# A change to a kernel

A Trainium2 kernel in raw Bass. Each change is traced through the code before it is run; then its result is given, and at the end why.

## The inputs

From the reference program:

~~~python
kernel_name = 'mk_hybrid_d4_jaxref_r8_7088c0'
~~~

The reference program's inputs, by name, type and shape:

~~~text
L0_attn_a_x: float32 [4, 512, 128]
L0_attn_a_c_attn_w: float32 [384, 128]
L0_attn_a_c_attn_b: float32 [384]
L0_attn_a_q2l_w: float32 [32, 8]
L0_attn_a_q2l_b: float32 [32]
L0_attn_a_kv2l_w: float32 [32, 8]
L0_attn_a_kv2l_b: float32 [32]
L0_attn_a_l2o_w: float32 [8, 32]
L0_attn_a_l2o_b: float32 [8]
L0_attn_a_wqk_w: float32 [32, 32]
L0_attn_a_wqk_b: float32 [32]
L0_attn_a_cproj_w: float32 [128, 128]
L0_attn_a_cproj_b: float32 [128]
L0_attn_b_w_qkv: float32 [384, 128]
L0_attn_b_w_fc: float32 [128, 128]
L0_attn_b_b_fc: float32 [128]
L0_attn_b_gamma: float32 [128]
L0_attn_b_beta: float32 [128]
L0_ffn_Wg: float32 [128, 8]
L0_ffn_W1: float32 [8, 128, 176]
L0_ffn_W2: float32 [8, 128, 176]
L0_ffn_W3: float32 [8, 176, 128]
L0_ffn_Ws1: float32 [128, 352]
L0_ffn_Ws2: float32 [128, 352]
L0_ffn_Ws3: float32 [352, 128]
L1_attn_a_norm_w: float32 [128]
L1_attn_a_a: float32 [16, 64, 64]
L1_attn_a_b: float32 [16, 8, 64]
L1_attn_a_c: float32 [16, 64, 8]
L1_attn_a_skip: float32 [16, 8]
L1_attn_a_w_out: float32 [128, 128]
L1_attn_a_b_out: float32 [128]
L1_attn_b_Wqkv: float32 [384, 128]
L1_attn_b_bqkv: float32 [384]
L1_attn_b_Wproj: float32 [128, 128]
L1_attn_b_bproj: float32 [128]
L1_attn_b_scale: float32 []
L1_ffn_router_weight: float32 [16, 128]
L1_ffn_e_bias: float32 [16]
L1_ffn_gate_w: float32 [16, 64, 128]
L1_ffn_up_w: float32 [16, 64, 128]
L1_ffn_down_w: float32 [16, 128, 64]
L1_ffn_sh_gate_w: float32 [128, 128]
L1_ffn_sh_up_w: float32 [128, 128]
L1_ffn_sh_down_w: float32 [128, 128]
L2_attn_a_in_proj_w: float32 [512, 128]
L2_attn_a_conv_w: float32 [256, 4]
L2_attn_a_conv_b: float32 [256]
L2_attn_a_x_proj_w: float32 [96, 256]
L2_attn_a_dt_proj_w: float32 [256, 64]
L2_attn_a_dt_proj_b: float32 [256]
L2_attn_a_A_log: float32 [256, 16]
L2_attn_a_D: float32 [256]
L2_attn_a_out_proj_w: float32 [128, 256]
L2_attn_b_in_proj_w: float32 [512, 128]
L2_attn_b_conv_w: float32 [256, 4]
L2_attn_b_conv_b: float32 [256]
L2_attn_b_x1_proj_w: float32 [40, 256]
L2_attn_b_dt1_proj_w: float32 [256, 8]
L2_attn_b_dt1_proj_b: float32 [256]
L2_attn_b_A1_log: float32 [256, 16]
L2_attn_b_D1: float32 [256]
L2_attn_b_x2_proj_w: float32 [40, 256]
L2_attn_b_dt2_proj_w: float32 [256, 8]
L2_attn_b_dt2_proj_b: float32 [256]
L2_attn_b_A2_log: float32 [256, 16]
L2_attn_b_D2: float32 [256]
L2_attn_b_out_proj_w: float32 [128, 256]
L2_ffn_w1_w: float32 [512, 128]
L2_ffn_w1_s: float32 [512]
L2_ffn_w2_w: float32 [512, 128]
L2_ffn_w2_s: float32 [512]
L2_ffn_h1_w: float32 [512, 512]
L2_ffn_h1_s: float32 [512]
L2_ffn_h2_w: float32 [512, 512]
L2_ffn_h2_s: float32 [512]
L2_ffn_w3_w: float32 [128, 512]
L2_ffn_w3_s: float32 [128]
L3_attn_a_Wq: float32 [256, 128]
L3_attn_a_Wk: float32 [256, 128]
L3_attn_a_Wv: float32 [256, 128]
L3_attn_a_Wo: float32 [128, 256]
L3_attn_b_Wk: float32 [128, 128]
L3_attn_b_Wv: float32 [128, 128]
L3_attn_b_Wr: float32 [128, 128]
L3_attn_b_Wo: float32 [128, 128]
L3_attn_b_time_decay: float32 [128]
L3_attn_b_time_first: float32 [128]
L3_ffn_phi_w: float32 [2048, 128]
L3_ffn_phi_b: float32 [2048]
L3_ffn_expert_w: float32 [64, 128, 128]
L3_ffn_expert_b: float32 [64, 128]
~~~

## The kernel

This version passes the check below. Parts that the changes do not touch are left out, as marked.

~~~python
from contextlib import ExitStack, contextmanager
import numpy as np
import concourse.bass as bass
from concourse import mybir
F32 = mybir.dt.float32
BF16 = mybir.dt.bfloat16
F16 = mybir.dt.float16
U32 = mybir.dt.uint32
ALU = mybir.AluOpType
ACT = mybir.ActivationFunctionType
AX = mybir.AxisListType
P = 128
BATCH, TIME = 4, 512
TOKENS = BATCH * TIME
CHUNK = 512
CHUNKS = TOKENS // CHUNK
TILES = TOKENS // P
QT = CHUNK // P
MASKED = -1e30
LOWEST = -3e38
HIGHEST = 3e38
# ... lines 22 to 28 left out
def stage(g, semaphores):
# ... lines 30 to 32 left out
    with ExitStack() as ctx:
        def sb(name, shape, dtype=F32):
            return ctx.enter_context(nc.sbuf_tensor(f"{name}_{n}", shape, dtype))
# ... lines 36 to 45 left out
def fixed(tensor, j):
    return tensor[:, j * CHUNK:(j + 1) * CHUNK]
class InnerNorm:
    SEMAPHORES = "n_centred n_squared n_var n_logged n_rstd n_normed"
    def __init__(self, g, sems, centre, var, sq, rstd, arrived=None, raised=None):
        self.g, self.centre, self.var, self.sq, self.rstd, self.arrived, self.raised = g, centre, var, sq, rstd, arrived, raised
        self.centred, self.squared, self.var_ready, self.logged, self.rstd_ready, self.normed = sems
# ... lines 53 to 56 left out
        nc.tensor.matmul(self.centre[c], g.centre, fixed(g.resid, c), start=True, stop=True).then_inc(self.centred, 1)
    def mean_chunk(self, pe, c):
        nc, g = self.g.nc, self.g
        pe.wait_ge(self.squared, c + 1)
# ... lines 61 to 73 stand in the diff
            act.wait_ge(self.centred, c + 1)
            nc.scalar.activation(self.sq[:, c, :], self.centre[c], ACT.Square).then_inc(self.squared, 1)
        def invert(c):
            act.wait_ge(self.var_ready, c + 1)
            nc.scalar.activation(self.rstd[:, c, :], self.var[c % 2], ACT.Ln, bias=g.eps5).then_inc(self.logged, 1)
            act.wait_ge(self.logged, c + 1)
            nc.scalar.activation(self.rstd[:, c, :], self.rstd[:, c, :], ACT.Exp, scale=-0.5).then_inc(self.rstd_ready, 1)
        if first == 0:
            nc.scalar.preload_act_table_set("natural_log_exp_and_others")
        for c in range(first, last):
            if c == first:
                square(c)
            if c + 1 < last:
                square(c + 1)
            invert(c)
    def vector(self, dve, c):
        nc, g = self.g.nc, self.g
        dve.wait_ge(self.rstd_ready, c + 1)
        if self.raised:
            nc.vector.scalar_tensor_tensor(out=fixed(g.normed, c), in0=self.centre[c], scalar=self.raised, in1=self.rstd[:, c, :],
                                           op0=ALU.mult, op1=ALU.mult).then_inc(self.normed, 1)
        else:
            nc.vector.tensor_tensor(fixed(g.normed, c), self.centre[c], self.rstd[:, c, :], ALU.mult).then_inc(self.normed, 1)
def latent_attention(g):
    nc, bank, w = g.nc, g.bank, g.w["l0a"]
    HEADS, HD, LAT, GROUPS, STEP = 16, 8, 32, 4, 4
    ITEMS = STEP * QT
    TURNS = CHUNKS * GROUPS
    RING, VALUES, FIRST = 12, 3, 1
    SCALE = LAT ** -0.5
    PARTS_DMA = 12 * 16
    MAXIMA = slice(96, 96 + 2 * STEP)
    with stage(g, InnerNorm.SEMAPHORES + " table_cast qkv_ready qkv_kept lat_ready turned roped qk_ready x_kept q1_kept k1_kept rest_ready k2_kept q2_kept low_kept "
                  "vlat_ready vl_kept v2_ready v_kept stacked0 stacked1 cleared score_ready max_ready maxt_ready hi_kept m_placed "
                  "st_ready exp_ready weighed logged inv_ready y_kept out_ready resid_done biased bounced_k bounced_q rows_set "
                  "max_twice sums_kept den_ready choice_made trimmed") as (sb, sems):
        (qkv_ready, qkv_kept, lat_ready, turned, roped, qk_ready, x_kept, q1_kept, k1_kept, rest_ready, k2_kept, q2_kept, low_kept,
         vlat_ready, vl_kept, v2_ready, v_kept, stacked0, stacked1, cleared, score_ready, max_ready, maxt_ready, hi_kept, m_placed,
         st_ready, exp_ready, weighed, logged, inv_ready, y_kept, out_ready, resid_done, biased, bounced_k, bounced_q, rows_set,
# ... lines 113 to 139 left out
        norm = InnerNorm(g, sems[:6], bank[2:6], bank[0:2], pt[:, 0:CHUNKS, :], pt[:, CHUNKS:2 * CHUNKS, :], g.x_loaded)
# ... lines 141 to 151 left out
        with nc.Block() as block:
            @block.tensor
            def _(pe):
# ... lines 155 to 164 left out
                def latents(i, m):
# ... lines 166 to 169 left out
                    if i == 0 and m == 1:
                        pe.wait_ge(norm.logged, CHUNKS)
# ... lines 172 to 193 left out
                def values(m):
                    pe.wait_ge(vl_kept, m + 1)
                    for kt in range(QT):
                        mm = nc.tensor.matmul(value_bank(m)[:, kt * LAT:(kt + 1) * LAT], vl[:, kt * P:(kt + 1) * P], w["l2o"],
                                              start=True, stop=True)
                    mm.then_inc(v2_ready, 1)
# ... lines 200 to 330 left out
            def _(act):
# ... lines 332 to 364 left out
                def log_sum(m):
                    act.wait_ge(den_ready, m + 1)
                    after(act, y_kept, m)
                    nc.scalar.activation(inv[:, :], VSUM, ACT.Ln).then_inc(logged, 1)
                def invert(m):
                    act.wait_ge(logged, m + 1)
# ... lines 371 to 415 left out
            def _(pool):
# ... lines 417 to 431 left out
                for q in range(TURNS * QT):
                    kt, first = q % QT, q * STEP % RING
# ... lines 434 to 453 left out
            def _(dve):
# ... lines 455 to 470 left out
                def left(i, m):
# ... lines 472 to 474 left out
                    nc.vector.tensor_tensor(rest[:, i, :], (kr, x)[i][:, :], (kp, qp)[i][:, m % 2, 0, :], ALU.subtract).then_inc(rest_ready, 1)
                def third(i, m):
# ... lines 477 to 479 left out
                    nc.vector.tensor_tensor((kp, qp)[i][:, m % 2, 2, :], rest[:, i, :], (kp, qp)[i][:, m % 2, 1, :],
                                            ALU.subtract).then_inc(low_kept, 1)
# ... lines 482 to 499 left out
                def place_maxima(m):
                    dve.wait_ge(hi_kept, m + 1)
                    nc.vector.scalar_tensor_tensor(out=qs1[MAXIMA, m % GROUPS, :, :],
# ... lines 503 to 505 left out
                                                   op0=ALU.mult, op1=ALU.subtract).then_inc(m_placed, 1)
# ... lines 507 to 573 left out
def chosen(nc, link, sb, name, values, pick, width):
    top = sb(f"{name}_top", [P, TILES, 8])
    rest = sb(f"{name}_rest", [P, TILES, width])
    for t in range(TILES):
        last = nc.vector.max(top[:, t, :], values[:, t, :])
    link(last)
    link(nc.vector.memset(top[:, :, pick:8], HIGHEST))
    for t in range(TILES):
        last = nc.vector.match_replace(rest[:, t, :], top[:, t, :], values[:, t, :], HIGHEST)
    link(last)
    link(nc.vector.tensor_tensor(rest[:], rest[:], values, ALU.not_equal))
    return top, rest
# ... lines 586 to 591 left out
        dve.wait_ge(step, count[0])
    def skip():
        count[0] += 1
    return link, skip
# ... lines 596 to 605 stand in the diff
        act.wait_ge(step, 5)
        nc.scalar.activation(self.e[:], self.e[:], ACT.Exp).then_inc(step, 1)
    def vector(self, nc, dve, step, sb, scores, weights, between):
        link, skip = linked(dve, step, between)
        top, picked = chosen(nc, link, sb, "r_e", scores[:], 2, 8)
        den = sb("r_den", [P, TILES])
        wide = [P, TILES, 8]
        link(nc.vector.tensor_tensor(self.e[:], scores[:], top[:, :, 0:1].broadcast_to(wide), ALU.subtract))
        dve.wait_ge(step, 6)
        skip()
        link(nc.vector.tensor_tensor(picked[:], picked[:], self.e[:], ALU.mult))
        link(nc.vector.tensor_reduce(den[:], picked[:], AX.X, ALU.add))
        link(nc.vector.reciprocal(den[:], den[:]))
        return nc.vector.tensor_tensor(weights, picked[:], den[:].unsqueeze(2).broadcast_to(wide), ALU.mult)
# ... lines 620 to 629 stand in the diff
    def scalar(self, nc, act, step):
        pass
    def vector(self, nc, dve, step, sb, scores, weights, between):
        link, _ = linked(dve, step, between)
        wide = [P, TILES, 16]
        biased = sb("r_biased", wide)
        hi = sb("r_hi", [P, TILES, 4, 2])
        lo = sb("r_lo", [P, TILES, 4, 2])
        best = sb("r_best", [P, TILES, 4])
        next1 = sb("r_next1", [P, TILES, 4])
        next2 = sb("r_next2", [P, TILES, 4])
        group = sb("r_group", [P, TILES, 8])
        total = sb("r_total", [P, TILES])
        tt = nc.vector.tensor_tensor
        link(nc.vector.memset(group[:], LOWEST))
        link(tt(biased[:], scores[:], self.g.w["l1f"]["e_bias"].unsqueeze(1).broadcast_to(wide), ALU.add))
        pairs = biased[:].rearrange("p t (q a) -> p t q a", a=2)
        pair = lambda x: x[:].rearrange("p t q a -> p t (q a)")
        link(tt(pair(hi), pairs[:, :, :, 0], pairs[:, :, :, 1], ALU.max))
        link(tt(pair(lo), pairs[:, :, :, 0], pairs[:, :, :, 1], ALU.min))
        link(tt(best[:], hi[:, :, :, 0], hi[:, :, :, 1], ALU.max))
        link(tt(next1[:], hi[:, :, :, 0], hi[:, :, :, 1], ALU.min))
        link(tt(next2[:], lo[:, :, :, 0], lo[:, :, :, 1], ALU.max))
        link(tt(next1[:], next1[:], next2[:], ALU.max))
        link(tt(group[:, :, 0:4], best[:], next1[:], ALU.add))
        _, g1 = chosen(nc, link, sb, "r_g", group[:], 2, 8)
        quads = lambda x: x[:].rearrange("p t (q a) -> p t q a", a=4)
        link(tt(quads(biased), quads(biased), g1[:, :, 0:4].unsqueeze(3).broadcast_to([P, TILES, 4, 4]),
                ALU.mult))
        _, hot = chosen(nc, link, sb, "r_e", biased[:], 4, 16)
        link(tt(weights, scores[:], hot[:], ALU.mult))
        link(nc.vector.tensor_reduce(total[:], weights, AX.X, ALU.add))
        link(nc.vector.tensor_scalar(total[:], total[:], self.TINY, None, ALU.add))
        link(nc.vector.reciprocal(total[:], total[:]))
        link(nc.vector.tensor_scalar(total[:], total[:], self.SCALE, None, ALU.mult))
# ... lines 665 to 685 stand in the diff
        edges = [k * router.width for k in range(experts) if m * P < k * router.width < (m + 1) * P]
        cut = edges[0] if edges else m * P + P // 2
        return [(0, cut - m * P, m * P // router.width), (cut - m * P, P, cut // router.width)]
    def routed_before(i):
        return i // EACH * ROUTED + max(0, i % EACH - SHARED)
    with stage(g, InnerNorm.SEMAPHORES + " gate_ready up_ready gated product_done weighed down_done resid_done cleared logit_ready "
                  "score_kept step weight_ready turned turn_kept stored found_most x1_kept x_cut most_kept most_turned top_kept most_spread scaled "
                  "scales_ready hi_made raised lo_made " + " ".join(f"spread{k}" for k in range(SLOTS))) as (sb, sems):
        (gate_ready, up_ready, gated, product_done, weighed, down_done, resid_done, cleared, logit_ready, score_kept, step,
         weight_ready, turned, turn_kept, stored, found_most, x1_kept, x_cut, most_kept, most_turned, top_kept, most_spread, scaled,
         scales_ready, hi_made, raised, lo_made) = sems[6:33]
        spread_in = sems[33:]
        wide = nc.dram_tensor(f"f_wide_{g.count}", (CHUNKS, 32, CHUNK), F32).ap()
        gate = sb("f_gate", [P, 2, CHUNK])
        hid = sb("f_hid", [P, RING, CHUNK])
# ... lines 701 to 707 stand in the diff
        scores = sb("r_scores", [P, TILES, experts])
        weights = sb("r_weights", [P, TILES, 32])
        flat = sb("r_flat", [P, CHUNK])
        router.e = sb("r_exp", [P, TILES, 8])
        with nc.Block() as block:
            @block.tensor
# ... lines 714 to 720 stand in the diff
                    if i >= 2:
# ... lines 722 to 733 stand in the diff
                    nc.tensor.matmul(bank[i % 2 * 2], w["gate"][:, m * P:(m + 1) * P], fixed(g.normed, c),
                                     start=True, stop=True).then_inc(gate_ready, 1)
                    if i >= 2:
                        pe.wait_ge(product_done, i - 1)
                    nc.tensor.matmul(bank[i % 2 * 2 + 1], w["up"][:, m * P:(m + 1) * P], fixed(g.normed, c),
                                     start=True, stop=True).then_inc(up_ready, 1)
                def three_products(home, matrix, m, c):
                    nc.tensor.matmul(home, cut_of(0, matrix, m), fixed(x_parts[:, 0, :], c), start=True, stop=False)
                    nc.tensor.matmul(home, cut_of(0, matrix, m), fixed(x_parts[:, 1, :], c), start=False, stop=False)
# ... lines 743 to 749 stand in the diff
                    nc.tensor.matmul(LOGITS[:, CHUNK - P - 1:CHUNK - P], g.ones_row, top[:, :], start=True, stop=True).then_inc(most_spread, 1)
                def down(i):
                    c, k = i // EACH, i % EACH
                    m = order[k]
                    if k == 0 and c < 2:
                        pe.wait_ge(norm.logged, CHUNKS)
                    elif k == 0:
                        pe.wait_ge(resid_done, c - 1)
                    if k < SHARED:
                        pe.wait_ge(product_done, i + 1)
                    else:
                        pe.wait_ge(weighed, routed_before(i) + 1)
                    nc.tensor.matmul(bank[4 + c % 2], w["down"][:, m * P:(m + 1) * P], hid[:, i % RING, :],
                                     start=(k == 0), stop=(k == EACH - 1)).then_inc(down_done, 1)
                def logits():
                    for t in range(TILES):
                        if t % QT == 0:
                            pe.wait_ge(norm.normed, t // QT + 1)
                        mm = nc.tensor.matmul(LOGITS[:, t * experts:(t + 1) * experts], g.normed[:, t * P:(t + 1) * P],
                                              w["router"], start=True, stop=True)
                    mm.then_inc(logit_ready, 1)
                def turn():
                    pe.wait_ge(weight_ready, 1)
                    for t in range(TILES):
                        at = slice(32 * (t // QT), 32 * (t // QT) + 32)
# ... lines 775 to 790 stand in the diff
                    if i >= LAG:
                        down(i - LAG)
            @block.scalar
            def _(act):
                def make_hi(matrix):
                    if matrix == 0:
                        act.wait_ge(scales_ready, 1)
                    nc.scalar.activation(cut[:, 0, matrix * COLS:(matrix + 1) * COLS], w[("gate", "up", "down")[matrix]], ACT.Copy,
                                         scale=raising).then_inc(hi_made, 1)
                norm.scalar(act)
                for i in range(ALL):
                    if i == router.SQUASH_AT:
# ... lines 803 to 809 stand in the diff
                        nc.scalar.copy(flat[:, :], TURNED).then_inc(turn_kept, 1)
                    act.wait_ge(gate_ready, i + 1)
                    if i >= 2:
# ... lines 813 to 826 stand in the diff
                    if matrix == 0:
                        pool.wait_ge(scales_ready, 1)
                    else:
                        pool.wait_ge(lo_made, matrix)
                    nc.gpsimd.tensor_scalar(left[:, 0:COLS], w[kind], raising, None, ALU.mult).then_inc(raised, 1)
                    pool.wait_ge(raised, matrix + 1)
                    pool.wait_ge(hi_made, matrix + 1)
                    here = slice(matrix * COLS, (matrix + 1) * COLS)
# ... lines 835 to 841 stand in the diff
                cut_inputs(3)
            @block.vector
            def _(dve):
                def product(i):
                    dve.wait_ge(up_ready, i + 1)
                    dve.wait_ge(gated, i + 1)
                    if i >= RING:
                        dve.wait_ge(down_done, i - RING + 1)
# ... lines 850 to 860 stand in the diff
                    nc.vector.tensor_reduce(found[:, matrix:matrix + 1], w[("gate", "up", "down")[matrix]], AX.X, ALU.max,
                                            apply_absolute_value=True).then_inc(found_most, 1)
                def keep_most():
                    dve.wait_ge(found_most, MATRICES)
                    nc.vector.tensor_reduce(most, found[:, 0:MATRICES], AX.X, ALU.max).then_inc(most_kept, 1)
                def make_scales():
                    dve.wait_ge(most_spread, 1)
                    nc.vector.tensor_scalar(most, LOGITS[:, CHUNK - P - 1:CHUNK - P], SMALLEST, None, ALU.max).then_inc(scaled, 1)
                    dve.wait_ge(scaled, 1)
                    nc.vector.reciprocal(lowering, most).then_inc(scaled, 1)
                    nc.vector.tensor_scalar(inverse, most, 1.0 / (W_RAISED * X_RAISED), None, ALU.mult)
                    dve.wait_ge(scaled, 2)
                    nc.vector.tensor_scalar(raising, lowering, W_RAISED, None, ALU.mult).then_inc(scales_ready, 1)
                def weigh(i):
                    n = routed_before(i)
                    dve.wait_ge(spread_in[n % SLOTS], (n // SLOTS + 1) * PIECES)
                    dve.wait_ge(product_done, i + 1)
                    nc.vector.tensor_tensor(hid[:, i % RING, :], hid[:, i % RING, :], share[:, n % SLOTS, :],
                                            ALU.mult).then_inc(weighed, 1)
                def add(c):
# ... lines 881 to 905 stand in the diff
                    if 0 <= j < ALL and j % EACH >= SHARED:
                        weigh(j)
                    j = i - LAG - 2
                    if j >= 0 and j % EACH == EACH - 1:
                        add(j // EACH)
            @block.sync
            def _(sp):
# ... lines 913 to 917 left out
                for n in range(CHUNKS * ROUTED):
                    if n >= SLOTS:
                        sp.wait_ge(weighed, n - SLOTS + 1)
                    for low, high, e in pieces(router.routed[n % ROUTED]):
# ... lines 922 to 927 left out
def plain_attention(g):
    nc, bank, w = g.nc, g.bank, g.w["l0b"]
    SCALE = P ** -0.5
    Q, K, V, H = bank[0], bank[1], bank[2], bank[3]
    with stage(g, InnerNorm.SEMAPHORES + " q_ready k_ready v_ready q_kept k_kept vsum_ready score_ready max_ready negated exp_ready "
                  "sum_inv row_ready diag_ready spread_ready fc_ready fc_kept scaled h_ready centred squared var_ready logged "
                  "rstd_ready normed resid_done") as (sb, sems):
        (q_ready, k_ready, v_ready, q_kept, k_kept, vsum_ready, score_ready, max_ready, negated, exp_ready, sum_inv, row_ready,
         diag_ready, spread_ready, fc_ready, fc_kept, scaled, h_ready, centred, squared, var_ready, logged, rstd_ready, normed,
         resid_done) = sems[6:]
        norm = InnerNorm(g, sems[:6], bank[0:4], bank[4:6], sb("n_sq", [P, CHUNKS, CHUNK]), sb("n_rs", [P, CHUNKS, CHUNK]))
# ... lines 939 to 953 left out
        with nc.Block() as block:
            @block.tensor
            def _(pe):
# ... lines 957 to 968 left out
                def values(b):
                    pe.wait_ge(norm.normed, max(3, b + 1))
                    if b >= 1:
                        pe.wait_ge(fc_kept, b)
                    if b >= 2:
                        pe.wait_ge(logged, b - 1)
                    nc.tensor.matmul(V, w["wqkv"][:, 2 * P:3 * P], fixed(g.normed, b), start=True, stop=True).then_inc(v_ready, 1)
                def scores(b):
                    pe.wait_ge(q_kept, b + 1)
                    pe.wait_ge(k_kept, b + 1)
                    if b == 0:
                        pe.wait_ge(norm.logged, CHUNKS)
# ... lines 981 to 1028 left out
            def _(act):
                def log(b):
# ... lines 1031 to 1033 left out
                    nc.scalar.activation(rstd[:, :], V, ACT.Ln, bias=g.eps5).then_inc(logged, 1)
                def root(b):
                    act.wait_ge(logged, b + 1)
# ... lines 1037 to 1072 left out
            def _(dve):
# ... lines 1074 to 1100 left out
                for b in range(CHUNKS + 2):
# ... lines 1102 to 1105 left out
                    if b < CHUNKS:
                        dve.wait_ge(v_ready, b + 1)
                        nc.vector.tensor_reduce(vsum[:, b:b + 1], V, AX.X, ALU.add).then_inc(vsum_ready, 1)
                    if 1 <= b <= CHUNKS:
                        hidden(b - 1)
                    if b < CHUNKS:
                        for qt in range(QT):
                            n = b * QT + qt + 1
                            dve.wait_ge(score_ready, n)
                            nc.vector.tensor_reduce(mx[:, b, qt:qt + 1], bank[4 + qt], AX.X, ALU.max).then_inc(max_ready, 1)
                            dve.wait_ge(max_ready, n)
                            nc.vector.tensor_scalar(neg[:, b, qt:qt + 1], mx[:, b, qt:qt + 1], -SCALE, None, ALU.mult).then_inc(negated, 1)
def recurrent_heads(g):
    nc, bank, w = g.nc, g.bank, g.w["l1a"]
    PAIRS, BLOCK = 8, 32
    GROUP = PAIRS // 2
    WIDTH = GROUP * BATCH
    BLOCKS, SPAN, RING = TIME // BLOCK, 128, 64
# ... lines 1124 to 1126 left out
    with stage(g, InnerNorm.SEMAPHORES + " weights_bounded a1_kept a_split b_raised b1_kept b_rest b2_kept b_rest2 b3_kept b_spread "
# ... lines 1128 to 1132 left out
        drive, state, first, rest = (drive0, drive1), (state0, state1), (first0, first1), (rest0, rest1)
# ... lines 1134 to 1143 left out
        x_parts = sb("h_xparts", [P, 2, TIME, BATCH], F16)
# ... lines 1145 to 1148 left out
        norm = InnerNorm(g, sems[:6], bank[0:4], bank[4:6], early[:, 0], early[:, 1])
        def columns_of(blk, grp):
            return bank[2 * (blk % 2) + grp].rearrange("p (s c) -> p s c", c=WIDTH)
        with nc.Block() as block:
            @block.tensor
            def _(pe):
                def mean_square(j):
                    pe.wait_ge(squared, j + 1)
                    if j >= 2:
                        pe.wait_ge(logged, j - 1)
# ... lines 1159 to 1186 left out
                def advance(i, grp):
                    here = columns_of(i // BLOCK, grp)[:, i % BLOCK, :]
# ... lines 1189 to 1194 left out
                    pe.wait_ge(first[grp], i)
# ... lines 1196 to 1228 left out
            def _(act):
                def invert(j):
                    act.wait_ge(ms_ready, j + 1)
                    nc.scalar.activation(fixed(rms, j), bank[6 + j % 2], ACT.Ln, bias=g.eps4).then_inc(logged, 1)
                    act.wait_ge(logged, j + 1)
# ... lines 1234 to 1251 left out
            def _(pool):
# ... lines 1253 to 1257 left out
                nc.gpsimd.tensor_tensor(b_left[:, :], w["b"], b_cut[:, 0, :], ALU.subtract).then_inc(b_rest, 1)
# ... lines 1259 to 1261 left out
                nc.gpsimd.tensor_tensor(b_left[:, :], b_left[:, :], b_cut[:, 1, :], ALU.subtract).then_inc(b_rest2, 1)
# ... lines 1263 to 1271 left out
                nc.gpsimd.tensor_tensor(c_left[:, :], w["c"], c_parts[:, 0, :], ALU.subtract).then_inc(c_rest, 1)
# ... lines 1273 to 1275 left out
                nc.gpsimd.tensor_tensor(c_left[:, :], c_left[:, :], c_parts[:, 1, :], ALU.subtract).then_inc(c_rest2, 1)
                pool.wait_ge(c_rest2, 1)
                nc.gpsimd.tensor_copy(c_parts[:, 2, :], c_left[:, :]).then_inc(c_split, 1)
                def cut_inputs(blk):
                    steps = slice(blk * BLOCK, (blk + 1) * BLOCK)
                    nc.gpsimd.tensor_copy(x_parts[:, 0, steps, :], xt[:, steps, :]).then_inc(x1_kept, 1)
                    pool.wait_ge(x1_kept, blk + 1)
                    nc.gpsimd.tensor_tensor(x_parts[:, 1, steps, :], xt[:, steps, :], x_parts[:, 0, steps, :], ALU.subtract).then_inc(x_split, 1)
# ... lines 1284 to 1289 left out
            def _(dve):
# ... lines 1291 to 1304 left out
                nc.vector.scalar_tensor_tensor(out=a_part[1], in0=at[:, :], scalar=RAISED, in1=a_part[0],
                                               op0=ALU.mult, op1=ALU.subtract).then_inc(a_split, 1)
# ... lines 1307 to 1313 left out
                nc.vector.tensor_copy(x_parts[:, 0, 0:BLOCK, :], xt[:, 0:BLOCK, :]).then_inc(x1_kept, 1)
                dve.wait_ge(x1_kept, 1)
                nc.vector.tensor_tensor(x_parts[:, 1, 0:BLOCK, :], xt[:, 0:BLOCK, :], x_parts[:, 0, 0:BLOCK, :], ALU.subtract).then_inc(x_split, 1)
                for i in range(TIME):
                    for grp in range(2):
                        dve.wait_ge(state[grp], i + 1)
                        nc.vector.tensor_scalar(ring[:, i % RING, grp, 0, :], now[:, grp, :], RAISED, None, ALU.mult).then_inc(first[grp], 1)
                        dve.wait_ge(first[grp], i + 1)
                        nc.vector.scalar_tensor_tensor(out=ring[:, i % RING, grp, 1, :], in0=now[:, grp, :], scalar=RAISED,
                                                       in1=ring[:, i % RING, grp, 0, :], op0=ALU.mult, op1=ALU.subtract).then_inc(rest[grp], 1)
# ... lines 1324 to 1341 left out
def cumulative_attention(g):
    nc, bank, w = g.nc, g.bank, g.w["l1b"]
# ... lines 1344 to 1346 left out
    with stage(g, InnerNorm.SEMAPHORES + " set_up shifts_ready falls_ready proj_ready shifted lowered exp_ready v_kept raised_k raised_q kv_done ksum "
                  "kvsum weighed den_ready logged inverted numer y_ready out_ready resid_done") as (sb, sems):
        (set_up, shifts_ready, falls_ready, proj_ready, shifted, lowered, exp_ready, v_kept, raised_k, raised_q, kv_done, ksum, kvsum, weighed, den_ready,
         logged, inverted, numer, y_ready, out_ready, resid_done) = sems[6:]
        norm = InnerNorm(g, sems[:6], bank[0:4], bank[4:6], sb("n_sq", [P, CHUNKS, CHUNK]), sb("n_rs", [P, CHUNKS, CHUNK]))
# ... lines 1352 to 1367 left out
        with nc.Block() as block:
            @block.tensor
            def _(pe):
# ... lines 1371 to 1384 left out
                def denominator(b):
                    pe.wait_ge(weighed, b + 1)
                    if b == 0:
                        pe.wait_ge(norm.logged, CHUNKS)
                    else:
                        pe.wait_ge(logged, b)
# ... lines 1391 to 1412 left out
            def _(act):
# ... lines 1414 to 1428 left out
                def invert(b):
# ... lines 1430 to 1432 left out
                    nc.scalar.activation(inv[:, :], DEN, ACT.Ln, bias=tiny[:, 0:1]).then_inc(logged, 1)
                    act.wait_ge(logged, b + 1)
# ... lines 1435 to 1469 left out
                def add(b):
                    dve.wait_ge(out_ready, b + 1)
                    nc.vector.scalar_tensor_tensor(out=fixed(g.resid, b), in0=OUT, scalar=w["bproj"], in1=fixed(g.resid, b),
                                                   op0=ALU.add, op1=ALU.add).then_inc(resid_done, 1)
# ... lines 1474 to 1496 left out
def scans_and_dense(g):
    nc, bank = g.nc, g.bank
# ... lines 1499 to 1574 left out
    with stage(g, InnerNorm.SEMAPHORES + " tables_cast decay_ready negated through_ready minus_ready taps_ready turned_over conv_ready conv_kept z_there z_kept "
# ... lines 1576 to 1586 left out
        wide = nc.dram_tensor(f"s_wide_{g.count}", (TURNS, 32, CHUNK), F32).ap()
        decay = sb("s_decay", [P, 3, 2 * N])
        skip = sb("s_skip", [P, 2, 2])
        through = sb("s_through", [P, 2, 2, P])
# ... lines 1591 to 1608 left out
        norm = InnerNorm(g, sems[:6], bank[4:8], bank[2:4], dbu[:, 0:4, 0, :], dbu[:, 0:4, 1, :])
# ... lines 1610 to 1631 left out
        def bc_rows(t):
            first = 64 if t < CHUNKS else 32
# ... lines 1634 to 1638 left out
        with nc.Block() as block:
# ... lines 1640 to 1935 left out
            def _(act):
# ... lines 1937 to 1961 left out
                def keep_gate(j, half):
                    act.wait_ge(pre_ready, pre_at[("gate", j, half)] + 1)
# ... lines 1964 to 1966 left out
                def squash(ju, jz):
# ... lines 1968 to 1971 left out
                    if jz is not None:
                        act.wait_ge(pre_free, pre_at[("gate", jz, 1)] + 1)
# ... lines 1974 to 2212 left out
            def _(dve):
# ... lines 2214 to 2236 left out
                def gate(j, half):
# ... lines 2238 to 2242 left out
                def add(j):
                    dve.wait_ge(pre_ready, pre_at[("out", j)] + 1)
                    x = fixed(g.resid, j % CHUNKS)
                    nc.vector.tensor_tensor(x, x, PRE, ALU.add).then_inc(pre_free, 1)
                def product(d, i):
                    m = ORDER[i]
                    dve.wait_ge(spare_ready, spare_at[(d, ("up", m))] + 1)
# ... lines 2250 to 2356 left out
def unit_attention(g):
    nc, bank, w = g.nc, g.bank, g.w["l3a"]
# ... lines 2359 to 2361 left out
    with stage(g, InnerNorm.SEMAPHORES + " proj_ready v_ready lowered exp_ready raised squared ss_ready rooted logged inv_ready unit_ready "
# ... lines 2363 to 2370 left out
        left = sb("u_left", [96, TOKENS])
        y = sb("u_y", [P, 2, 2, CHUNK])
        ORDER = (0, 2, 1, 3)
        norm = InnerNorm(g, sems[:6], (bank[6], bank[7], bank[0], bank[1]), bank[4:6], qk[:, 1, :, :], st)
# ... lines 2375 to 2377 left out
        with nc.Block() as block:
            @block.tensor
            def _(pe):
# ... lines 2381 to 2430 left out
                def values(s):
                    b, p, kt = place(s)
                    pe.wait_ge(v_kept, b * 2 + 2)
                    for j in range(2):
                        pe.wait_ge(masked, 2 * s + j + 1)
                        if kt == 0 and s:
                            pe.wait_ge(y_ready, (2 * b + p - 1) * 2 + j + 1)
                        nc.tensor.matmul(bank[6 + j][:, kt * P:CHUNK], vw[:, b % 2, kt, 2 * p + j, :], st[:, (2 * s + j) % 4, kt * P:CHUNK],
                                         start=(kt == 0), stop=(kt == QT - 1)).then_inc(pv_ready, 1)
# ... lines 2440 to 2591 left out
                def add(b):
                    dve.wait_ge(out_ready, b + 1)
                    nc.vector.tensor_tensor(fixed(g.resid, b), fixed(g.resid, b), bank[5], ALU.add).then_inc(resid_done, 1)
# ... lines 2595 to 2613 left out
def decayed_sum(g):
    nc, bank, w = g.nc, g.bank, g.w["l3b"]
    HOME = ((6, 7, 0), (1, 2, 3))
    with stage(g, InnerNorm.SEMAPHORES + " rate_ready decay_ready bonus_ready filled spread first_set proj_ready k_kept gate_ready kv_ready "
# ... lines 2618 to 2620 left out
        norm = InnerNorm(g, sems[:6], bank[0:4], bank[4:6], sb("n_sq", [P, CHUNKS, CHUNK]), sb("n_rs", [P, CHUNKS, CHUNK]))
# ... lines 2622 to 2626 left out
        gate = sb("w_gate", [P, 2, CHUNK])
        s = sb("w_s", [P, 1 + CHUNK])
        both = sb("w_both", [P, CHUNK])
# ... lines 2630 to 2695 left out
                def add(b):
                    dve.wait_ge(out_ready, b + 1)
                    nc.vector.tensor_tensor(fixed(g.resid, b), fixed(g.resid, b), bank[4 + b % 2], ALU.add).then_inc(resid_done, 1)
# ... lines 2699 to 2715 left out
def soft_experts(g):
    nc, bank, w = g.nc, g.bank, g.w["l3f"]
# ... lines 2718 to 2723 left out
    with ExitStack() as ctx:
        yt = ctx.enter_context(nc.sbuf_tensor(f"x_yt_{g.count}", [P, STILES, P], F32))
        with stage(g, InnerNorm.SEMAPHORES + " turned xt_kept logit_ready max_ready lowered raw_kept exp_ready "
# ... lines 2727 to 2735 left out
            UNIT = 2
# ... lines 2737 to 2778 left out
            with nc.Block() as block:
# ... lines 2780 to 2999 left out
                def _(dve):
# ... lines 3001 to 3060 left out
                    for u in range(UNITS):
                        dve.wait_ge(weighed, u + 1)
                        first = (u - 1) * UNIT if u else TILES - UNIT
# ... lines 3064 to 3066 left out
                def _(sp):
# ... lines 3068 to 3072 left out
                    for u in range(1, UNITS):
# ... lines 3074 to 3083 left out
                        first = (u - 1) * UNIT
# ... lines 3085 to 3208 left out
def build(nc, args, places, first=0, last=99):
    g = Core(nc)
    with ExitStack() as ctx:
        def sb(name, shape, dtype=F32):
            return ctx.enter_context(nc.sbuf_tensor(name, shape, dtype))
        g.resid = sb("resid", [P, TOKENS])
        g.normed = sb("normed", [P, TOKENS])
        g.mark = sb("mark", [P, 1])[:, :]
        g.mark2 = sb("mark2", [P, 2])
        psum = ctx.enter_context(nc.psum_tensor("psum", [P, 8, CHUNK], F32))
        g.bank = [psum[:, i, :] for i in range(8)]
        g.banks = Banks(psum)
        g.loaded, g.w, g.cut, g.cut_scale, g.cuts_made = {}, {}, {}, {}, set()
# ... lines 3222 to 3233 left out
        g.ident_bf, g.before, g.ones3 = (cbf[n] for n in ("ident", "before", "ones3"))
# ... lines 3235 to 3288 left out
        for part, blocks in ((slice(0, 1), ("l0a",)), (slice(1, 4), ("l0f", "l0b")),
# ... lines 3290 to 3293 left out
            with ExitStack() as turn:
                place_weights([k for k in blocks if k not in tensors],
                              lambda name, shape: turn.enter_context(nc.sbuf_tensor(name, shape, F32)))
                if "l0a" in blocks:
                    g.wide = turn.enter_context(nc.sbuf_tensor("c_wide", [P, widths["cbf"]], F32))[:, :]
# ... lines 3299 to 3302 left out
                for k in blocks:
                    if "gate" in places[k]:
                        wide = 2 * places[k]["gate"][2]
                        g.cut[k] = turn.enter_context(nc.sbuf_tensor(f"cut_{k}", [P, 2, wide], F16))
# ... lines 3307 to 3326 left out
        self.psum = psum
# ... lines 3328 to 3359 left out
~~~

## The check

Each version is built for the chip and then run in the instruction-level simulator with its race detector on. The run must end, and the outputs must be finite and agree with the reference within bounds. A version can fail by a data race, a semaphore race, a deadlock, NaN or inf, wrong values, a read of memory that it has not written, or a refusal by the build. The simulator fills memory that was never written with NaN and refuses most reads of bytes that still belong to an earlier tile.

## Change 1, to the kernel above

~~~diff
--- before.py
+++ after.py
@@ -61,13 +61,15 @@
         if c >= 2:
             pe.wait_ge(self.logged, c - 1)
         nc.tensor.matmul(self.var[c % 2], g.mean_of, self.sq[:, c, :], start=True, stop=True).then_inc(self.var_ready, 1)
-    def tensor(self, pe, first=0, last=CHUNKS):
+    def tensor(self, pe, first=0, last=CHUNKS, behind=()):
         for c in range(first, last):
             if c == first:
                 self.centre_chunk(pe, c)
             if c + 1 < last:
                 self.centre_chunk(pe, c + 1)
             self.mean_chunk(pe, c)
+            if c - first < len(behind):
+                behind[c - first]()
     def scalar(self, act, first=0, last=CHUNKS):
         nc, g = self.g.nc, self.g
         def square(c):
@@ -596,10 +598,10 @@
 class TopTwoRouter:
     pack, squash, experts = "l0f", ACT.Copy, 8
     shared, routed, width = (11, 12, 13), tuple(range(11)), 176
-    LAG, AHEAD, LOGITS_AT, SQUASH_AT, EXP_AT, TURN_AT, KEEP_AT = 15, 2, 1, 1, 5, 9, 9
-    TURN_MOST_AT, TOP_AT, SPREAD_MOST_AT, SCALE_AT, CUT_AT = 3, 1, 4, 2, (5, 6, 9)
-    WEIGHTS_EARLY = False
-    BESIDE = {2: (1,), 4: (2,), 5: (3, 4), 9: (5,)}
+    AHEAD, LOGITS_AT, SQUASH_AT, TURN_AT, KEEP_AT = 2, 1, 1, 9, 9
+    TURN_MOST_AT, TOP_AT, SPREAD_MOST_AT, SCALE_AT, CUT_AT = 3, 1, 4, 2, (5, 6)
+    LAGS, EXPS_AT, WEIGHTS_EARLY = (15, 19), (5, 6), False
+    BESIDES = ({2: (1,), 4: (2,), 5: (3, 4), 9: (5,)}, {1: (1,), 2: (2,), 3: (3, 4), 5: (5,), 8: (6,)})
     def __init__(self, g):
         self.g = g
     def scalar(self, nc, act, step):
@@ -620,10 +622,9 @@
 class GroupedRouter:
     pack, squash, experts = "l1f", ACT.Sigmoid, 16
     shared, routed, width = (8,), tuple(range(8)), 64
-    LAG, AHEAD, LOGITS_AT, SQUASH_AT, EXP_AT, TURN_AT, KEEP_AT = 24, 2, 1, 1, None, 17, 17
-    TURN_MOST_AT, TOP_AT, SPREAD_MOST_AT, SCALE_AT, CUT_AT = 2, 0, 3, 1, (3, 4, 6)
-    WEIGHTS_EARLY = True
-    BESIDE = {n: (k + 1,) for k, n in enumerate((3, 6, 8, 9, 10, 12, 13, 14, 15, 17, 18, 19, 20, 21, 22))}
+    AHEAD, LOGITS_AT, SQUASH_AT, TURN_AT, KEEP_AT = 2, 1, 1, 18, 18
+    LAGS, EXPS_AT, WEIGHTS_EARLY = (27, 27), (None, None), True
+    BESIDES = 2 * ({n: (k + 1,) for k, n in enumerate((3, 6, 8, 9, 10, 12, 13, 14, 15, 17, 18, 19, 20, 21, 22))},)
     SCALE, TINY = 2.5, 1e-20
     def __init__(self, g):
         self.g = g
@@ -665,21 +666,22 @@
         return tt(weights, weights, total[:].unsqueeze(2).broadcast_to(wide), ALU.mult)
 def gated_experts(g, router):
     nc, bank, w = g.nc, g.bank, g.w[router.pack]
-    experts, LAG = router.experts, router.LAG
+    again = int(router.pack in g.cuts_made)
+    g.cuts_made.add(router.pack)
+    experts, LAG, BESIDE, EXP_AT = router.experts, router.LAGS[again], router.BESIDES[again], router.EXPS_AT[again]
+    cuts_first, cuts_beside = not again and router.WEIGHTS_EARLY, not again and not router.WEIGHTS_EARLY
     order = router.shared + router.routed
     SHARED, ROUTED, EACH = len(router.shared), len(router.routed), len(order)
     ALL = CHUNKS * EACH
     RING, SLOTS, PIECES = LAG + 3, 12, 2 * 16
     LOGITS, TURNED = bank[6], bank[7]
     X_RAISED = 2.0 ** 12
-    CUT_FROM, SOON, PARTS_RING = EACH, 4, 6
+    CUT_FROM = EACH if cuts_beside else 0
     COLS = w["down"].shape[1]
     cut, scale = g.cut[router.pack], g.cut_scale[router.pack]
     most, inverse, raising, lowering, both_scale, out_scale = (scale[:, k:k + 1] for k in range(6))
     W_RAISED, H_RAISED, SMALLEST = 2.0 ** 14, 0.5, 1e-9
     MATRICES = 2
-    makes_cuts = router.pack not in g.cuts_made
-    g.cuts_made.add(router.pack)
     def cut_of(part, matrix, m):
         return cut[:, part, matrix * COLS + m * P:matrix * COLS + (m + 1) * P]
     def pieces(m):
@@ -701,7 +703,7 @@
         norm = InnerNorm(g, sems[:6], bank[0:4], bank[4:6], hid[:, RING - 2 * CHUNKS:RING - CHUNKS, :], hid[:, RING - CHUNKS:RING, :],
                          raised=X_RAISED)
         x_parts = sb("f_xparts", [P, 2, TOKENS], F16)
-        left = sb("f_left", [P, PARTS_RING * CHUNK])
+        left = sb("f_left", [P, COLS]) if cuts_beside else None
         top = sb("f_top", [1, 1])
         found = sb("f_found", [P, 3])
         share = sb("f_share", [P, SLOTS, CHUNK])
@@ -714,7 +716,9 @@
             def _(pe):
                 def gate_up(i):
                     c, m = i // EACH, order[i % EACH]
-                    if i < 2:
+                    if CUT_FROM == 0 and i == 0:
+                        pe.wait_ge(norm.logged, CHUNKS)
+                    elif i < 2:
                         pe.wait_ge(norm.normed, 2 * i + 2)
                     elif i == 2:
                         pe.wait_ge(norm.normed, CHUNKS)
@@ -722,12 +726,13 @@
                         pe.wait_ge(gated, i - 1)
                     if i >= CUT_FROM:
                         if i % EACH == 0:
-                            pe.wait_ge(x_cut, c)
-                        if makes_cuts and i == CUT_FROM:
+                            pe.wait_ge(x_cut, c + (CUT_FROM == 0))
+                        if not again and i == CUT_FROM:
                             pe.wait_ge(lo_made, 1)
                         three_products(bank[i % 2 * 2], 0, m, c).then_inc(gate_ready, 1)
-                        pe.wait_ge(product_done, i - 1)
-                        if makes_cuts and i == CUT_FROM:
+                        if i >= 2:
+                            pe.wait_ge(product_done, i - 1)
+                        if not again and i == CUT_FROM:
                             pe.wait_ge(lo_made, 2)
                         three_products(bank[i % 2 * 2 + 1], 1, m, c).then_inc(up_ready, 1)
                         return
@@ -743,7 +748,8 @@
                     return nc.tensor.matmul(home, cut_of(1, matrix, m), fixed(x_parts[:, 0, :], c), start=False, stop=True)
                 def turn_most():
                     pe.wait_ge(most_kept, 1)
-                    pe.wait_ge(score_kept, 1)
+                    if cuts_beside:
+                        pe.wait_ge(score_kept, 1)
                     nc.tensor.matmul(LOGITS[0:1, CHUNK - P:CHUNK], most, g.ident, start=True, stop=True).then_inc(most_turned, 1)
                 def spread_most():
                     pe.wait_ge(top_kept, 1)
@@ -775,16 +781,16 @@
                         mm = nc.tensor.matmul(TURNED[at, t % QT * P:(t % QT + 1) * P], weights[:, t, :], g.ident,
                                               start=True, stop=True)
                     mm.then_inc(turned, 1)
-                norm.tensor(pe)
+                norm.tensor(pe, behind=(turn_most, spread_most) if cuts_first else ())
                 pe.wait_ge(g.loaded[router.pack], 16)
                 for i in range(ALL + LAG):
                     if i == router.LOGITS_AT:
                         logits()
                     if i == router.TURN_AT:
                         turn()
-                    if makes_cuts and i == router.TURN_MOST_AT:
+                    if cuts_beside and i == router.TURN_MOST_AT:
                         turn_most()
-                    if makes_cuts and i == router.SPREAD_MOST_AT:
+                    if cuts_beside and i == router.SPREAD_MOST_AT:
                         spread_most()
                     if i < ALL:
                         gate_up(i)
@@ -803,7 +809,7 @@
                         act.wait_ge(logit_ready, 1)
                         nc.scalar.activation(scores[:], LOGITS[:, 0:TILES * experts].rearrange("p (t e) -> p t e", e=experts),
                                              router.squash, scale=1.0 / X_RAISED).then_inc(score_kept, 1)
-                    if i == router.EXP_AT:
+                    if i == EXP_AT:
                         router.scalar(nc, act, step)
                     if i == router.KEEP_AT:
                         act.wait_ge(turned, 1)
@@ -813,14 +819,16 @@
                         act.wait_ge(product_done, i - 1)
                     nc.scalar.activation(gate[:, i % 2, :], bank[i % 2 * 2], ACT.Silu,
                                          scale=inverse if i >= CUT_FROM else 1.0 / X_RAISED).then_inc(gated, 1)
-                    if makes_cuts and i in router.CUT_AT[0:2]:
+                    if cuts_beside and i in router.CUT_AT:
                         make_hi(router.CUT_AT.index(i))
             @block.gpsimd
             def _(pool):
                 def cut_inputs(c):
                     pool.wait_ge(norm.normed, c + 1)
+                    if CUT_FROM == 0 and c == 1:
+                        pool.wait_ge(x_cut, 1)
                     nc.gpsimd.tensor_copy(fixed(x_parts[:, 0, :], c), fixed(g.normed, c)).then_inc(x1_kept, 1)
-                    pool.wait_ge(x1_kept, c)
+                    pool.wait_ge(x1_kept, c + (CUT_FROM == 0))
                     nc.gpsimd.tensor_tensor(fixed(x_parts[:, 1, :], c), fixed(g.normed, c), fixed(x_parts[:, 0, :], c), ALU.subtract).then_inc(x_cut, 1)
                 def make_lo(matrix):
                     kind = ("gate", "up", "down")[matrix]
@@ -835,7 +843,7 @@
                     nc.gpsimd.tensor_tensor(cut[:, 1, here], left[:, 0:COLS], cut[:, 0, here], ALU.subtract).then_inc(lo_made, 1)
                 nc.gpsimd.memset(weights[:], 0.0).then_inc(cleared, 1)
                 cut_inputs(1)
-                if makes_cuts:
+                if cuts_beside:
                     make_lo(0)
                     make_lo(1)
                 cut_inputs(2)
@@ -850,11 +858,13 @@
                     nc.vector.scalar_tensor_tensor(out=hid[:, i % RING, :], in0=bank[i % 2 * 2 + 1],
                                                    scalar=inverse if i >= CUT_FROM else 1.0 / X_RAISED,
                                                    in1=gate[:, i % 2, :], op0=ALU.mult, op1=ALU.mult).then_inc(product_done, 1)
-                    if makes_cuts and i == router.TOP_AT:
-                        dve.wait_ge(most_turned, 1)
-                        nc.vector.tensor_reduce(top[:, :], LOGITS[0:1, CHUNK - P:CHUNK], AX.X, ALU.max).then_inc(top_kept, 1)
-                    if makes_cuts and i == router.SCALE_AT:
+                    if cuts_beside and i == router.TOP_AT:
+                        keep_top()
+                    if cuts_beside and i == router.SCALE_AT:
                         make_scales()
+                def keep_top():
+                    dve.wait_ge(most_turned, 1)
+                    nc.vector.tensor_reduce(top[:, :], LOGITS[0:1, CHUNK - P:CHUNK], AX.X, ALU.max).then_inc(top_kept, 1)
                 def find_most(matrix):
                     if matrix == 0:
                         dve.wait_ge(g.loaded[router.pack], 16)
@@ -881,25 +891,51 @@
                     dve.wait_ge(down_done, (c + 1) * EACH)
                     nc.vector.tensor_tensor(fixed(g.resid, c), fixed(g.resid, c), bank[4 + c % 2], ALU.add).then_inc(resid_done, 1)
                 def between(n):
-                    for i in router.BESIDE.get(n, ()):
+                    for i in BESIDE.get(n, ()):
                         product(i)
-                if makes_cuts and router.WEIGHTS_EARLY:
+                def make_cuts(matrix):
+                    here = slice(matrix * COLS, (matrix + 1) * COLS)
+                    kind = ("gate", "up")[matrix]
+                    if matrix == 0:
+                        dve.wait_ge(scales_ready, 1)
+                    nc.vector.tensor_scalar(cut[:, 0, here], w[kind], raising, None, ALU.mult).then_inc(hi_made, 1)
+                    dve.wait_ge(hi_made, matrix + 1)
+                    nc.vector.scalar_tensor_tensor(out=cut[:, 1, here], in0=w[kind], scalar=raising, in1=cut[:, 0, here],
+                                                   op0=ALU.mult, op1=ALU.subtract).then_inc(lo_made, 1)
+                def cut_first_inputs():
+                    dve.wait_ge(norm.normed, 1)
+                    nc.vector.tensor_copy(fixed(x_parts[:, 0, :], 0), fixed(g.normed, 0)).then_inc(x1_kept, 1)
+                    dve.wait_ge(x1_kept, 1)
+                    nc.vector.tensor_tensor(fixed(x_parts[:, 1, :], 0), fixed(g.normed, 0), fixed(x_parts[:, 0, :], 0),
+                                            ALU.subtract).then_inc(x_cut, 1)
+                if cuts_first:
                     for matrix in range(MATRICES):
                         find_most(matrix)
                     keep_most()
-                for c in range(CHUNKS):
-                    norm.vector(dve, c)
-                if makes_cuts and not router.WEIGHTS_EARLY:
+                    keep_top()
+                norm.vector(dve, 0)
+                if CUT_FROM == 0:
+                    cut_first_inputs()
+                if cuts_first:
+                    make_scales()
+                norm.vector(dve, 1)
+                if cuts_first:
+                    make_cuts(0)
+                norm.vector(dve, 2)
+                if cuts_first:
+                    make_cuts(1)
+                norm.vector(dve, 3)
+                if cuts_beside:
                     find_most(0)
                 product(0)
-                if makes_cuts and not router.WEIGHTS_EARLY:
+                if cuts_beside:
                     for matrix in range(1, MATRICES):
                         find_most(matrix)
                     keep_most()
                 dve.wait_ge(score_kept, 1)
                 dve.wait_ge(cleared, 1)
                 router.vector(nc, dve, step, sb, scores, weights[:, :, 0:experts], between).then_inc(weight_ready, 1)
-                for i in range(sum(map(len, router.BESIDE.values())) + 1, ALL + LAG + 3):
+                for i in range(sum(map(len, BESIDE.values())) + 1, ALL + LAG + 3):
                     if i < ALL:
                         product(i)
                     j = i - LAG + router.AHEAD
~~~

### Trace

1. Hunks in order.
- `InnerNorm.tensor` gains `behind`, callables run after `mean_chunk(first + k)`.
- Both routers: `LAG`, `EXP_AT` and `BESIDE` become per-call pairs. The Grouped lag goes from 24 to 27 and its turn and keep points from 17 to 18. TopTwo's second call gets lag 19, exp at 6 and six products beside the router.
- `gated_experts`: `again`, `cuts_first` and `cuts_beside` are set, and `CUT_FROM` is 0 unless `cuts_beside`.
- `left` shrinks to `[P, COLS]` or becomes None.
- `gate_up`: the first wait, the `x_cut` count, the `lo_made` waits and the `product_done` wait (banks 0 to 3).
- `turn_most` waits for `score_kept` only if `cuts_beside`; `norm.tensor` may run `turn_most` and `spread_most` (bank 6).
- ACT: `EXP_AT` and the `make_hi` condition.
- Pool: `cut_inputs` counts for `x1_kept` and `x_cut`.
- DVE: `keep_top`, `make_cuts`, `cut_first_inputs`, and the norm loop unrolled.

2. Space. `left` was 6*512*4 = 12288 bytes. TopTwo has 14 blocks, so COLS is about 1792, 7168 bytes, on its first call and nothing later. `hid` grows by 3 slots of 2 KiB (Grouped) or 4 slots (TopTwo again), 6 or 8 KiB, less than the 12 KiB released. No growth. `left` is used by `make_lo`, called only under `cuts_beside`, so None is never indexed.

3. Could `behind` deadlock on the Grouped first call? PE: centre 0, centre 1, mean 0, then `turn_most` waits `most_kept` 1. DVE starts with `find_most(0)`, `find_most(1)`, `keep_most`, none of which waits on the norm, then `keep_top` waits `most_turned` 1, which `turn_most` gives. After mean 1, `spread_most` waits `top_kept` 1, given. DVE then takes `norm.vector(0)`, needing `rstd_ready` 1 from ACT after var 0. `make_scales` waits `most_spread` 1, which PE reaches once `squared` is 2. No cycle.

4. Bank 6 without the `score_kept` wait: `turn_most`, `keep_top`, `spread_most` and `make_scales` alternate by `most_turned`, `top_kept`, `most_spread`. `logits()` writes bank 6 at i = 1, after `gate_up(0)` has waited `lo_made` 1 and 2. `make_cuts(0)` begins with `dve.wait_ge(scales_ready, 1)`, and the scales follow the read of column 383 through `scaled`. Closed.

5. `make_cuts`: `cut[:, 0, here]` is written, `hi_made` is waited to `matrix + 1`, then `cut[:, 1, here]` is written with `lo_made`. DVE is the only writer here; `make_hi` and `make_lo` need `cuts_beside`. Operands are SBUF tensors with one `[P, 1]` scalar, legal. PE waits `lo_made` 1 before the gate products and 2 before the up products.

6. Semaphores shared by DVE and Pool. DVE raises `x1_kept` to 1, waits for it, then raises `x_cut` to 1. Pool's `cut_inputs(1)` first does `pool.wait_ge(x_cut, 1)`, then raises `x1_kept` to 2 and waits for `c + 1` = 2; chunk 2 waits 3, chunk 3 waits 4. The increments are strictly ordered, so no wait can be met by a different increment. PE waits `x_cut` 1, 2, 3, 4 at the chunk starts, matching. In TopTwo's first call DVE never raises them and the old counts c remain.

7. Turn points. Grouped: DVE does products 0 to 15 before `weight_ready`, so `product_done` is 16. PE at i = 17 waits `product_done` 16: met; then `turn()` at 18 waits `weight_ready`. ACT at i = 17 waits `product_done` 16: met; at 18 it waits `turned`. No cycle. TopTwo again: products 0 to 6 give 7; PE at i = 8 waits 7: met; the turn is at 9. Exp: ACT waits `step` 5 at i = 6, after Silu 0 to 5. DVE's product 5 sits at link 5 and needs `gated` 6, given before the exp. Product 6 at count 8 needs `gated` 7, which comes after the exp, and DVE reaches it only after `step` 6. Closed.

8. Lag and ring. Grouped RING 30: product 30 waits `down_done` 1, and `down(0)` runs at PE i = 27. `down(1)` needs `weighed` 1, issued by DVE at i = 26. TopTwo again, RING 22: product i waits down i - 22, made at PE trip i - 3, whose weigh is at DVE trip i - 5. The last trips run to ALL + LAG + 2, so `add(3)` is reached. `down(2 * EACH)` waits `resid_done` 1, added LAG + 2 trips after block EACH - 1. Closed.

9. Now the waits of `gate_up(0)`. The old line for i = 0 was `pe.wait_ge(norm.normed, 2 * i + 2)`, normed 2. Trip 0 writes bank 0 (gate) and bank 1 (up). `norm` has `centre = bank[0:4]`, and `norm.vector(c)` reads `self.centre[c]`, so normed 2 is the end of the reads of banks 0 and 1. The new line is `pe.wait_ge(norm.logged, CHUNKS)`. `logged` is raised by ACT's Ln over banks 4 and 5; it says nothing of DVE's reads of banks 0 to 3. Does another wait replace normed 2?

10. First Grouped call: `lo_made` 1 is waited before bank 0 and 2 before bank 1. On DVE `make_cuts(0)` comes behind `norm.vector(1)`. The Trainium skill's PSUM page gives VectorE's queue as strict FIFO, and its VectorE page has the next op start once the pipe empties, so the read of bank 1 lies behind `lo_made` 2. Ordered.

11. Calls with `again` = 1 (the second entry of each pair exists for them): CUT_FROM is 0 and `if not again and i == CUT_FROM` is false, so neither `lo_made` wait is made. What is left is `logged` 4, then `x_cut` 1. DVE's order is `norm.vector(0)`, `cut_first_inputs()` (raises `x_cut` to 1), then `norm.vector(1)`. So `x_cut` 1 covers the read of bank 0 through `dve.wait_ge(norm.normed, 1)`, but it is raised before the read of bank 1 is issued.

12. PE then issues three matmuls into bank 0, passes over `if i >= 2`, and issues three into bank 1: `three_products(bank[i % 2 * 2 + 1], 1, m, c)`. Does anything else from DVE reach PE? `norm.tensor` waits `squared` and `logged`, both ACT; ACT's `square` and `invert` wait `centred`, `var_ready` and `logged`, never `normed`. `g.loaded` is a DMA. `logits()` and the normed 4 wait come at i = 1, after the write. No path leads from `norm.vector(1)` to the first up product.

13. Timing: `logged` 4 comes roughly two ACT inversions after `rstd_ready` 2, so in a typical run DVE's read may already be over and values may come out right. That is a delay, not an order. The PSUM page says PE writing and VectorE reading one bank and quadrant at once is a collision and asks for a semaphore by bank.

14. Weighing: space, counts, scales and turn points close. The open place is bank 1 in the later calls, where the new `norm.logged` wait stands for the lost normed 2. The race detector should report PE's write of bank 1 against DVE's read in `norm.vector(1)`. The forecast is a data race; the remaining doubt is whether the detector flags an unordered pair that is apart in simulated time.

Verdict before the run: it fails with a data race (chance of passing: 20 in 100).

### Result

The version failed with a data race.

~~~text
PsumBankConflict: PSUM bank conflict (core 0): PE WRITE(psum) and the earlier DVE READ(psum) both use PSUM bank 1, partitions 0-31, and nothing orders them: the earlier instruction is DVE instruction #988 and engine PE is only synchronized with DVE instructions through #987.
Prior Instruction I-8151 : DVE TensorScalarPtr wait:S[n_rstd_4]>=2 out=[dt.float32@normed_set+512:[[2048, 128], [1, 512]]] in=[dt.float32@psum_set+512:[[4096, 128], [1, 512]], 4096, dt.float32@f_hid_4_set+9728:[[11264, 128], [1, 512]]] op0=AluOpType.mult reverse0=False op1=AluOpType.mult reverse1=False apply_transpose=False is_tensor_scalar_addr=False is_scalar_tensor_tensor=True is_tensor_tensor_scan=False negate_second_output=False  update:S[n_normed_4]++1
Current Instruction I-7328 :  PE Matmult out=[dt.float32@psum_set+512:[[4096, 128], [1, 512]]] in=[dt.float16@f_xparts_4_set:[[4096, 128], [1, 512]], dt.float16@cut_l0f_set+3200:[[7168, 128], [1, 128]]] start_tensor_calc=True stop_tensor_calc=False tile_size=(128, 128) tile_position=(0, 0) 
~~~

## Trying a fix

Steps 11 and 12 found it. PE's first up product into bank 1 (I-7328, reading cut_l0f) has no order behind I-8151, DVE #988, the n_normed_4 increment of `norm.vector(1)`. PE holds DVE only through #987, below the read that the lost normed 2 covered. Before the bank 1 write, normed 2 must return.

~~~diff
--- before.py
+++ after.py
@@ -733,4 +733,6 @@
                         if i >= 2:
                             pe.wait_ge(product_done, i - 1)
+                        else:
+                            pe.wait_ge(norm.normed, 2)
                         if not again and i == CUT_FROM:
                             pe.wait_ge(lo_made, 2)
~~~

Normed 2 is raised by the DVE read of bank 1 itself, so the first up product now follows it; bank 0 stays covered by `x_cut` 1. DVE reaches `norm.vector(1)` without waiting for any gate product, so no cycle arises. At i = 1 normed 4 was already waited for, and later increments follow the counted one. The remaining risk is a fault in the Grouped calls or in left-out lines that this stop hid. Chance of passing: 87 in 100.

The patched version passed the check.

The run confirms that the race is gone and that the Grouped calls and left-out lines hid no further fault in this check; it was not run on a chip. The patch cures the fault. At i = 1, and on the first Grouped call, the new wait adds nothing. The up product and the read in `norm.vector(1)` use the same bank, so no permitted overlap of the two is lost. The head of `gate_up(0)` would serve too, but would hold the gate product back as well.

## Why change 1 failed

In the passing kernel, `pe.wait_ge(norm.normed, 2 * i + 2)` at i = 0 put both banks behind their DVE reads. The deciding rule comes from the detector's message, and the Trainium skill's PSUM page agrees: guard each bank by semaphore. An overlap on a chip raises `PSUM_COLLISION` and mostly gives the reader wrong data; whether timing makes these two overlap is not run.

The trace in hindsight. The trace's forecast was right. Steps 9, 11 and 12 decided it.

Step 6, "first does `pool.wait_ge(x_cut, 1)`": the first wait is `pool.wait_ge(norm.normed, c + 1)`, so 2.

Step 10, "the next op start once the pipe empties": the VectorE page adds that a next op that is not held starts earlier. Its "lies behind `lo_made` 2" is reversed: the read is issued ahead of `lo_made` 1 already.

Step 12's "No path" rested partly on the left-out head of `centre_chunk`, which the message confirms, and step 7 on the left-out body of `linked`. Step 13's timing was a guess. The result bears on step 14's doubt: the message reports the missing order and prints no times, so it does not show how far apart the two ran. The patched version leaves the `logged` wait in place and adds the missing `normed` 2 beside the bank 1 write.

To carry over. When a wait on a reader's semaphore is removed or exchanged for another wait, check each PSUM bank written next on every branch, repeat calls included, for a wait or a chain of waits that orders the write after the last read of that bank.
